# A change to a kernel

A Trainium2 kernel in raw Bass. Each change is traced through the code before it is run; then its result is given, and at the end why.

## The inputs

From the reference program:

~~~python
kernel_name = 'mk_conv_attn_hybrid_d2_conv_nchw1024_r4_29b6e8'
~~~

The reference program's inputs, by name, type and shape:

~~~text
x: float32 [16, 256, 14, 14]
L0_conv_w1: float32 [64, 256, 1, 1]
L0_conv_b1: float32 [64]
L0_conv_g1: float32 [64]
L0_conv_be1: float32 [64]
L0_conv_w2: float32 [64, 64, 3, 3]
L0_conv_b2: float32 [64]
L0_conv_g2: float32 [64]
L0_conv_be2: float32 [64]
L0_conv_w3: float32 [256, 64, 1, 1]
L0_conv_b3: float32 [256]
L0_conv_g3: float32 [256]
L0_conv_be3: float32 [256]
L0_conv_residual_scale: float32 [1]
L1_attn_w_qkv: float32 [256, 768]
L1_attn_w_out: float32 [256, 256]
L1_attn_b_out: float32 [256]
L1_ffn_gate_w: float32 [256, 8]
L1_ffn_gate_b: float32 [8]
L1_ffn_w1: float32 [8, 256, 1024]
L1_ffn_b1: float32 [8, 1024]
L1_ffn_w2: float32 [8, 1024, 256]
L1_ffn_b2: float32 [8, 256]
~~~

## The kernel

This version passes the check below. Parts that the changes do not touch are left out, as marked.

~~~python
from contextlib import ExitStack
import concourse.bass as bass
from concourse import mybir
F32 = mybir.dt.float32
I32 = mybir.dt.int32
FR = mybir.dt.float32r
U32 = mybir.dt.uint32
ALU = mybir.AluOpType
ACT = mybir.ActivationFunctionType
X = mybir.AxisListType.X
B, C, HW, SIDE = 16, 256, 196, 14
TOKENS = B * HW
MID = 64
HALF = HW // 2
TILES = B * 2
CHUNKS = 8
CW = 2 * HW
HEADS, DH = 16, 16
E, FF = 8, 1024
BN_EPS = LN_EPS = 1e-5
COLS = -(-TOKENS // 128) + 1
NONE = E * COLS
ROW = C + E + 1
SLOTS = (2 * TOKENS - E) // 128 + E
W1HI, W1LO, W2HI, W2LO = 0, 2 * FF, 4 * FF, 6 * FF
WSET = 8 * FF
BSET = FF + C
UNITS = 2 * E
UW = 2 * FF
EARLY = 2
RAWS = 3
X_PARTS = ((0, 2), (2, 4), (4, 8), (8, 12), (12, 16))
LAG = {"in": 0, "norm": 1, "qkv": 2, "soft": 3, "ctx": 4, "out": 5, "norm2": 6}
STEPS = {
    "in": {"vec": ["mix0", "mix1"], "act": ["relu0", "relu1", "keep"], "pe": ["turn"]},
    "norm": {"vec": ["stat0", "stat1", "agg0", "agg1"], "act": ["norm0", "norm1", "xT"], "pe": ["xT"], "pool": ["bias"]},
    "qkv": {"pe": ["v", "q", "k"]},
    "soft": {"vec": ["kneg", "qmax", "qsub", "qsum", "qrec", "krec"],
             "act": ["v", "kexp0", "kexp1", "qexp", "kT"], "pe": ["kT"], "pool": ["q"]},
    "ctx": {"vec": ["ctx0", "ctx1"], "act": ["proj"], "pe": ["ctx", "proj"]},
    "out": {"vec": ["add"], "pe": ["out"]},
    "norm2": {"vec": ["stat0", "stat1", "agg0", "agg1"], "act": ["norm0", "norm1", "xT"], "pe": ["xT", "logits"]},
    "root": {"vec": ["eps", "seed", "guess"] + [f"newton{k}{m}" for k in range(3) for m in range(3)] + ["shift"]},
    "route": {"vec": ["bias", "max", "sub", "sum", "top0", "top1", "top2", "top3", "at0", "at1", "at2", "at3",
                      "atf", "den", "den2", "ones", "denr", "both", "count", "comb", "run", "scale",
                      "pos", "prods", "sums", "slots"],
              "act": ["exp"], "pe": ["rank"]},
}
ROUTE_LAG = 8
FILL = 3
SLOTS_A = B + 9
RING = 8
XR, YS = 8, 4
SOON = 4
def after(stage, engine, name, i):
    steps = STEPS[stage][engine]
    return i * len(steps) + steps.index(name) + 1
def moe_block(nc, x, w1t, w2t, w3t, norms, res_scale, wqkv, wout, bout, gate_w, gate_b, ew1, ew2, eb, out):
    split_w = nc.dram_tensor("split_weights", [E, 128, 2, 2 * UW], F32, kind="Internal").ap()
    norm_rows = nc.dram_tensor("rows_by_expert", [128 * (NONE + 1), ROW], F32, kind="Internal").ap()
    ctx = ExitStack()
    with ctx:
        def sb(name, shape, dt=F32):
            return ctx.enter_context(nc.sbuf_tensor(name, shape, dt))
        def sem(name):
            return ctx.enter_context(nc.semaphore(name))
        img = sb("img", [128, B, 4 * HW])
        vecs = sb("vecs", [128, 3, 3, 2])
        bst = sb("bst", [128, 2, CHUNKS, 6])
        bmv = sb("bmv", [128, 2, 2])
        bn = sb("bn", [128, 8, 2])
        rs = sb("rs", [128, 6])
        coef = sb("coef", [128, 3, 2, 2])
        wq = sb("wq", [128, 2, 3 * C])
        wo = sb("wo", [128, 2, C])
        bo2 = sb("bo2", [HALF, 2, C])
        gw = sb("gw", [128, 2, E])
        gb = sb("gb", [HALF, 4, E])
        ident = sb("ident", [128, 128])
        ones = sb("ones", [HALF, 128])
        upper = sb("upper", [HALF, HALF])
        heads = sb("heads", [128, 128])
        iotf = sb("iotf", [128, 64])
        expert_id = sb("expert_id", [HALF, 4, E])
        expert_row = sb("expert_row", [HALF, 4, E])
        tokid_i = sb("tokid_i", [HALF, TILES], I32)
        xT = sb("xT", [128, 2, 2, HW])
        stt = sb("stt", [HALF, 2, 2, 2, 6])
        mv = sb("mv", [HALF, 2, 2, 2, 2])
        sm = sb("sm", [HALF, 2, 4, 2, 2])
        qr = sb("qr", [HALF, 2, 3, 2 * HEADS])
        kx = sb("kx", [128, 2, 3, 2])
        lg = sb("lg", [HALF, 2, 4, E])
        rt = sb("rt", [HALF, 12, 4, E])
        rv = sb("rv", [HALF, 2, 8, 4])
        top = sb("top", [HALF, 4, 8])
        topi = sb("topi", [HALF, 4, 8], U32)
        topf = sb("topf", [HALF, 2, 4])
        run = sb("run", [HALF, 2, E])
        slot = sb("slot", [HALF, 2, 2, 4], U32)
        padrow = sb("padrow", [128, ROW])
        pad_at = sb("pad_at", [HALF, E], I32)
        cnti = sb("cnti", [128, 2, E], I32)
        ntl = sb("ntl", [128, 6, E])
        whole = sb("whole", [128, SOON, E])
        late = sb("late", [128, SOON])
        latei = sb("latei", [128, 2, SOON], I32)
        lt = sb("lt", [128, E, E])
        big = sb("big", [128, 2, 64, E])
        iot = big[:, 0].rearrange("p a e -> p (a e)")[:, 0:64].bitcast(I32)
        tb = sb("tb", [128, 5, 64])
        tbi = sb("tbi", [128, 2, 64], I32)
        packed = sb("packed", [128, 2, SLOTS // 4])
        packedi = sb("packedi", [128, SLOTS // 4], I32)
        last_tile = sb("last_tile", [128, E], I32)
        is_expert = big[:, 1]
        wset = sb("wset", [128, 2 * WSET], FR)
        bset = sb("bset", [128, 2 * BSET])
        wsel = sb("wsel", [128, E])
        meta = sb("meta", [128, 2])
        raw = [wset[:, a * UW:(a + 1) * UW].bitcast(F32) for a in range(RAWS)]
        both_parts = [wset[:, (RAWS + 2 * a) * UW:(RAWS + 2 * a + 2) * UW] for a in range(2)]
        part_hi = [parts[:, 0:UW] for parts in both_parts]
        part_lo = [parts[:, UW:2 * UW] for parts in both_parts]
        with ExitStack() as scope:
            def mem(name, shape, dt=F32):
                return scope.enter_context(nc.sbuf_tensor(name, shape, dt))
            pad = mem("pad", [128, B * 256], FR)
            mid2 = mem("mid2", [128, TOKENS])
            relu = mem("relu", [128, 2, CW])
            w1s = mem("w1s", [128, 2, 128])
            w2s = mem("w2s", [128, 9, MID])
            w2c = mem("w2c", [128, 9, 2, MID], FR)
            cr = mem("cr", [128, 2, CW])
            w3s = mem("w3s", [128, C])
        with ExitStack() as scope:
            def mem(name, shape):
                return scope.enter_context(nc.sbuf_tensor(name, shape, F32))
            tc = mem("tc", [128, 2, 2, HW])
            xh = mem("xh", [HALF, 2, 2, C])
            qe = mem("qe", [HALF, 2, 2 * C])
            qn = mem("qn", [HALF, 2, 2 * C])
            ek = mem("ek", [128, 2, 2, HW])
# ... lines 144 to 147 left out
            xT2 = mem("xT2", [128, 2, 2, HW])
            rows = mem("rows", [HALF, RING, 2, ROW])
        xr = sb("xr", [128, XR, ROW])
        xrTh = sb("xrTh", [128, 2, C], FR)
        xrTl = sb("xrTl", [128, 2, C], FR)
# ... lines 153 to 155 left out
        yb = sb("yb", [128, 2, C])
        ys = sb("ys", [128, YS, C])
        ps = ctx.enter_context(nc.psum_tensor("ps", [128, 8, 512], F32))
        psT, psX, psQ, psK, psV = (ps[:, n, :] for n in range(5))
# ... lines 160 to 178 left out
        S = {st: {en: sem(f"{st}_steps_of_{en}") for en in STEPS[st]} for st in STEPS}
        s_rows = [sem(f"rows_sent_to_experts{a}") for a in range(RING // 2)]
        s_tok = sem("token_numbers_written")
        s_ends = sem("expert_ends_padded")
        s_res = sem("residual_written")
# ... lines 184 to 191 left out
        s_w = sem("expert_weights_loaded")
        s_xr = [sem(f"rows_loaded{b}") for b in range(XR)]
        s_ws = sem("weight_picked")
        s_meta = sem("row_ends_kept")
# ... lines 196 to 201 left out
        s_hT = sem("hidden_turned")
        s_hhi = sem("turned_hidden_leading")
        s_hlo = sem("turned_hidden_rest")
        s_yp = sem("expert_products")
        s_y1 = sem("expert_biased")
        s_y = sem("expert_rows_ready")
        s_add = sem("rows_added")
        s_go = sem("adding_may_start")
        ps_chunk = lambda c, n=128: ps[0:n, c, 0:CW]
        block = ctx.enter_context(nc.Block())
        def wait_for(eng, stage, engine, name, i):
            if i >= 0:
                eng.wait_ge(S[stage][engine], after(stage, engine, name, i))
        @block.sync
        def _(sp):
            for q, (lo, hi) in enumerate(X_PARTS):
                for k in range(2):
                    sp.dma_start(img[:, lo:hi, k * HW:(k + 1) * HW],
                                 x[lo:hi, k * 128:(k + 1) * 128, :].rearrange("b p n -> p b n")
                                 ).then_inc(s_x[q], 16)
            for h in range(2):
                part = slice(h * MID, (h + 1) * MID)
                sp.dma_start(w2s[part, :, :], w2t.rearrange("y x i o -> i (y x) o")).then_inc(s_wc, 16)
            sp.dma_start(w3s[0:MID, :], w3t).then_inc(s_wc, 16)
            def rest_made(u):
                if u < EARLY:
                    sp.wait_ge(s_lo, u + 1)
                else:
                    sp.wait_ge(s_lo_vec, u - EARLY + 1)
            def load_matrix(u):
                if u >= RAWS:
                    rest_made(u - RAWS)
                src = ew1[u // 2] if u % 2 == 0 else ew2[u // 2]
                sp.dma_start(raw[u % RAWS].rearrange("p (k f) -> p k f", k=2 if u % 2 == 0 else 8),
                             src.rearrange("(k p) f -> p k f", p=128)).then_inc(s_raw[u % RAWS], 16)
            def store_parts(u):
                sp.wait_ge(s_hi, u + 1)
                rest_made(u)
                sp.dma_start(split_w[u // 2, :, u % 2, :],
                             both_parts[u % 2].bitcast(F32)).then_inc(s_split[u % 2], 16)
            load_matrix(0)
            load_matrix(1)
            sp.dma_start(wq[:, :, :], wqkv.rearrange("(k p) n -> p k n", p=128)).then_inc(s_wa, 16)
            sp.dma_start(wo[:, :, :], wout.rearrange("(k p) n -> p k n", p=128)).then_inc(s_wa, 16)
            sp.dma_start(gw[:, :, :], gate_w.rearrange("(k p) n -> p k n", p=128)).then_inc(s_wa, 16)
            for j in range(2):
                sp.dma_start(bo2[:, j, :], bout.rearrange("(a n) -> a n", a=1).to_broadcast([HALF, C])).then_inc(s_wa, 16)
            for j in range(4):
                sp.dma_start(gb[:, j, :], gate_b.rearrange("(a n) -> a n", a=1).to_broadcast([HALF, E])).then_inc(s_wa, 16)
            load_matrix(2)
            def load_expert(e, end=None):
                p, w = e % 2, WSET // WPARTS
                if e:
                    sp.wait_ge(s_w, LOAD_E * e)
                for n in range(WPARTS):
                    if end is not None and n == 0:
                        sp.wait_ge(s_hb, end * 2)
                    if end is not None and n == WPARTS // 2:
                        sp.wait_ge(s_y1, end)
                    sp.dma_start(wset[:, p * WSET + n * w:p * WSET + (n + 1) * w].bitcast(F32),
                                 split_w[e].rearrange("p m n -> p (m n)")[:, n * w:(n + 1) * w]).then_inc(s_w, 16)
                sp.dma_start(bset[:, p * BSET:(p + 1) * BSET],
                             eb[e:e + 1, :].to_broadcast([128, BSET])).then_inc(s_w, 16)
            sp.wait_ge(s_const, NCONST)
            sp.dma_start(norm_rows[128 * NONE:128 * (NONE + 1), :], padrow[:, :]).then_inc(s_ends, 16)
            sp.dma_start(out[TOKENS:TOKENS + 128, :], padrow[:, 0:C]).then_inc(s_padw, 16)
            def split_step(u):
                store_parts(u)
                if u + RAWS < UNITS:
                    load_matrix(u + RAWS)
            for u in range(EARLY):
                split_step(u)
            for n in range(SLOTS_A):
                if n + EARLY < UNITS:
                    split_step(n + EARLY)
                i = n - LAG["out"]
                if 0 <= i < B:
                    wait_for(sp, "out", "vec", "add", i)
                    sp.dma_start(out[i * HW:(i + 1) * HW, :].rearrange("(j p) d -> p j d", p=HALF),
                                 img[0:HALF, i, 0:2 * C].rearrange("p (j d) -> p j d", j=2)).then_inc(s_res, 16)
                if n == UNITS - EARLY:
                    for a in range(2):
                        sp.wait_ge(s_split[a], 16 * UNITS // 2)
                    load_expert(0)
                if n == UNITS - EARLY + 2:
                    load_expert(1)
            sp.wait_ge(s_ends, 16)
            sp.wait_ge(s_tab, 1)
            for e in range(E):
                at = sp.value_load(pad_at[0:1, e:e + 1], min_val=0, max_val=128 * (NONE - 1))
                sp.dma_start(norm_rows[bass.ds(at, 128), :], padrow[:, :]).then_inc(s_ends, 16)
            sp.wait_ge(s_tab, TAB_STEPS)
            ends = [sp.value_load(last_tile[0:1, e - 2:e - 1], min_val=1, max_val=SLOTS) for e in range(2, E)]
            for e in range(2, E):
                load_expert(e, ends[e - 2])
        @block.gpsimd
        def _(pool):
            count = [0]
            def built(ins):
                ins.then_inc(s_const, 1)
                count[0] += 1
                pool.wait_ge(s_const, count[0])
            built(pool.memset(pad[:, :].bitcast(F32), 0.0))
            for t, v in ((ident, 0.0), (ones, 1.0), (upper, 1.0), (heads, 1.0), (padrow, 0.0)):
                built(pool.memset(t[:, :], v))
            built(pool.memset(run[:, :, :], 0.0))
            built(pool.memset(lt[:, :, :], 1.0))
            built(pool.iota(tokid_i[:, :], pattern=[[HALF, TILES]], base=0, channel_multiplier=1))
            built(pool.iota(iot, pattern=[[1, 64]], base=0, channel_multiplier=0))
            built(pool.affine_select(out=ident[:, :], in_=ident[:, :], compare_op=ALU.not_equal, fill=1.0,
                                     base=0, pattern=[[-1, 128]], channel_multiplier=1))
            built(pool.affine_select(out=upper[:, :], in_=upper[:, :], compare_op=ALU.is_gt, fill=0.0,
                                     base=0, pattern=[[1, HALF]], channel_multiplier=-1))
            hv = heads[:, :].rearrange("p (h d) -> p h d", d=DH)
            built(pool.affine_select(out=hv, in_=hv, compare_op=ALU.is_ge, fill=0.0,
                                     base=0, pattern=[[-DH, 8], [0, DH]], channel_multiplier=1))
            built(pool.affine_select(out=hv, in_=hv, compare_op=ALU.is_ge, fill=0.0,
                                     base=DH - 1, pattern=[[DH, 8], [0, DH]], channel_multiplier=-1))
            built(pool.affine_select(out=lt[:, :, :], in_=lt[:, :, :], compare_op=ALU.is_ge, fill=0.0,
                                     base=0, pattern=[[1, E], [-1, E]], channel_multiplier=0))
            built(pool.iota(padrow[:, C + E:ROW].bitcast(I32), pattern=[[0, 1]], base=TOKENS, channel_multiplier=1))
            built(pool.tensor_copy(iotf[:, :], iot))
            for j in range(4):
                built(pool.tensor_copy(expert_id[:, j, :], iot[0:HALF, 0:E]))
            for j in range(4):
                built(pool.tensor_scalar(expert_row[:, j, :], expert_id[:, j, :], float(128 * COLS), None, ALU.mult))
            built(pool.memset(w3s[MID:128, :], 0.0))
            built(pool.memset(mid2[MID:128, :], 0.0))
            assert count[0] == NCONST
            def split_rest(u):
                a = u % 2
                pool.wait_ge(s_hi, u + 1)
                pool.tensor_tensor(part_lo[a], raw[u % RAWS], part_hi[a].bitcast(F32), ALU.subtract).then_inc(s_lo, 1)
            pool.wait_ge(s_wh, 1)
            pool.tensor_tensor(w2c[:, :, 1, :], w2s[:, :, :], w2c[:, :, 0, :].bitcast(F32),
                               ALU.subtract).then_inc(s_wl, 1)
            pool.wait_ge(s_fin, 4)
            for u in range(EARLY):
                split_rest(u)
            def norm_bias(i):
                wait_for(pool, "norm", "act", "norm1", i)
                t = img[0:HALF, i, 0:2 * C]
                pool.tensor_tensor(t, t, bo2[:, :, :].rearrange("p j d -> p (j d)"), ALU.add).then_inc(S["norm"]["pool"], 1)
            def soft_q(i):
                p = i % 2
                wait_for(pool, "soft", "vec", "qrec", i)
                wait_for(pool, "ctx", "pe", "ctx", i - 2)
                pool.tensor_tensor(qn[:, p, :].rearrange("p (g d) -> p g d", d=DH),
                                   qe[:, p, :].rearrange("p (g d) -> p g d", d=DH),
                                   qr[:, p, 2, :].unsqueeze(2).to_broadcast([HALF, 2 * HEADS, DH]),
                                   ALU.mult).then_inc(S["soft"]["pool"], 1)
            def send_rows(g, j):
                at = 2 * g % RING + j
                if j == 0:
                    wait_for(pool, "route", "vec", "scale", g)
                    wait_for(pool, "norm2", "act", "norm1", 2 * g + 1)
                    pool.tensor_copy(rows[:, at:at + 2, :, C + E:ROW].bitcast(I32).rearrange("p i j r -> p (i j r)"),
                                     tokid_i[:, 4 * g:4 * g + 4]).then_inc(s_tok, 1)
                    pool.wait_ge(s_tok, g + 1)
                    wait_for(pool, "route", "vec", "slots", g)
                for h in range(2):
                    for k in range(2):
                        t = 2 * j + h
                        pool.indirect_dma_start(norm_rows, bass.IndirectOffsetOnAxis(slot[:, g % 2, k, t:t + 1], 0),
                                                rows[:, at, h, :], None).then_inc(s_rows[g % (RING // 2)], 16)
            pool.wait_ge(s_wa, 9 * 16)
            for n in range(SLOTS_A):
                if 0 <= n - LAG["norm"] < B:
                    norm_bias(n - LAG["norm"])
                if 0 <= n - LAG["soft"] < B:
                    soft_q(n - LAG["soft"])
                if n >= ROUTE_LAG + 2:
                    send_rows((n - ROUTE_LAG - 2) // 2, n % 2)
            send_rows(B // 2 - 1, 1)
            pool.wait_ge(s_res, 16 * B)
            pool.wait_ge(s_padw, 16)
            def add_rows(i, r):
                pool.wait_ge(s_y, i + 1)
                if not isinstance(i, int) or i >= 1:
                    pool.wait_ge(s_add, i * 16)
                pool.sem_inc(s_go, 1)
                pool.indirect_dma_start(out, bass.IndirectOffsetOnAxis(xr[:, r % XR, C + E:ROW].bitcast(U32), 0), ys[:, r % YS, :], None,
                                        compute_op=ALU.add).then_inc(s_add, 16)
            pool.sem_inc(s_go, YS)
            for i in range(SLOTS):
                add_rows(i, i)
            pool.wait_ge(s_add, 16 * SLOTS)
        @block.scalar
        def _(act):
            def split_leading(u):
                a = u % 2
                act.wait_ge(s_raw[u % RAWS], 16 * (u // RAWS + 1))
                if u >= 2:
                    act.wait_ge(s_split[a], 16 * (u // 2))
                act.copy(part_hi[a], raw[u % RAWS]).then_inc(s_hi, 1)
            act.dma_start(w1s[:, :, 0:MID], w1t.rearrange("(k p) m -> p k m", p=128)).then_inc(s_w1, 16)
            act.dma_start(vecs[:, :, :, :], norms).then_inc(s_wc, 16)
            act.dma_start(rs[:, 0:1], res_scale.rearrange("(a b) -> a b", a=1).to_broadcast([128, 1])).then_inc(s_wc, 16)
            act.wait_ge(s_wc, 16 * NCW)
            act.copy(w2c[:, :, 0, :], w2s[:, :, :]).then_inc(s_wh, 1)
            act.wait_ge(s_sp, 1)
            act.activation(rs[:, 2:3], rs[:, 1:2], ACT.Exp, scale=-1.0).then_inc(s_sp, 1)
            act.wait_ge(s_sp, 3)
            act.activation(rs[:, 4:5], rs[:, 3:4], ACT.Ln).then_inc(s_sp, 1)
            def apply(layer, c, out):
                n = (128, MID)[layer]
                act.activation(out, ps_chunk(c, n), ACT.Relu, bias=coef[0:n, layer, 1, 0:1],
                               scale=coef[0:n, layer, 0, 0:1]).then_inc(s_ca, 1)
            act.wait_ge(s_fin, 2)
            for c in range(CHUNKS):
                if c >= 2:
                    act.wait_ge(s_pl, c - 1)
                apply(0, c, relu[:, c % 2, :])
            for c in range(CHUNKS):
                act.wait_ge(s_conv, CHUNKS + c + 1)
                if c >= 2:
                    act.wait_ge(s_cs, c - 1)
                act.copy(cr[0:MID, c % 2, :], ps[MID:128, c, 0:CW]).then_inc(s_cr, 1)
            for u in range(2):
                split_leading(u)
            act.wait_ge(s_fin, 4)
            for c in range(CHUNKS):
                apply(1, c, mid2[0:MID, c * CW:(c + 1) * CW])
            for c in range(CHUNKS):
                for h in range(2):
                    act.wait_ge(s_st3, 2 * c + h + 1)
                    act.copy(img[:, 2 * c:2 * c + 2, (2 + h) * HW:(3 + h) * HW],
                             ps_chunk((2 * c + h) % 8).rearrange("p (b n) -> p b n", b=2)).then_inc(s_ca, 1)
            def in_relu(i):
                p = i % 2
                for k in range(2):
                    wait_for(act, "in", "vec", f"mix{k}", i)
                    act.activation(tc[:, p, k, :], tc[:, p, k, :], ACT.Relu,
                                   bias=coef[:, 2, 1, k:k + 1]).then_inc(S["in"]["act"], 1)
            def in_keep(i):
                wait_for(act, "in", "pe", "turn", i)
                act.copy(img[0:HALF, i, 0:2 * C], psT[0:HALF, :]).then_inc(S["in"]["act"], 1)
            def normalise(stage, which, i, n, out):
                act.wait_ge(S["root"]["vec"], n * len(STEPS["root"]["vec"]))
                for j in range(2):
                    act.activation(out[j], img[0:HALF, i, j * C:(j + 1) * C], ACT.Identity,
                                   scale=sm[:, n % 2, 1, which, j:j + 1],
                                   bias=sm[:, n % 2, 3, which, j:j + 1]).then_inc(S[stage]["act"], 1)
            def norm_norm(i, n):
                wait_for(act, "norm", "pe", "xT", i - 2)
                normalise("norm", 0, i, n, [xh[:, i % 2, j, :] for j in range(2)])
            def norm2_norm(i, n):
                if i >= RING:
                    g = (i - RING) // 2
                    act.wait_ge(s_rows[g % (RING // 2)], 128 * (g // (RING // 2) + 1))
                normalise("norm2", 1, i, n, [rows[:, i % RING, j, 0:C] for j in range(2)])
            def norm_xT(i):
                wait_for(act, "norm", "pe", "xT", i)
                wait_for(act, "qkv", "pe", "k", i - 2)
                act.copy(xT[:, i % 2, :, :].rearrange("p k n -> p (k n)"), psX[:, 0:CW]).then_inc(S["norm"]["act"], 1)
            def soft_v(i):
                wait_for(act, "qkv", "pe", "v", i)
                wait_for(act, "out", "pe", "out", i - 3)
                act.copy(vT[:, i % 3, :, :].rearrange("p k n -> p (k n)"), psV[:, 0:CW]).then_inc(S["soft"]["act"], 1)
            def soft_exps(i):
                p = i % 2
                wait_for(act, "soft", "vec", "kneg", i)
                wait_for(act, "soft", "pe", "kT", i - 2)
                for h in range(2):
                    act.activation(ek[:, p, h, :], psK[:, h * HW:(h + 1) * HW], ACT.Exp, bias=kx[:, p, 0, h:h + 1],
                                   accum_out=kx[:, p, 1, h:h + 1]).then_inc(S["soft"]["act"], 1)
                wait_for(act, "soft", "vec", "qsub", i)
                act.activation(qe[:, p, :], qe[:, p, :], ACT.Exp, scale=float(DH) ** -0.5).then_inc(S["soft"]["act"], 1)
            def soft_kT(i):
                p = i % 2
                wait_for(act, "soft", "pe", "kT", i)
                wait_for(act, "ctx", "pe", "ctx", i - 2)
                act.copy(ekt[:, p, :, :].rearrange("p j d -> p (j d)"), psE[0:HALF, :]).then_inc(S["soft"]["act"], 1)
            def ctx_proj(i):
                wait_for(act, "ctx", "pe", "proj", i)
                wait_for(act, "out", "pe", "out", i - 2)
                act.copy(pr[:, i % 2, :, :].rearrange("p k d -> p (k d)"), psE[:, :]).then_inc(S["ctx"]["act"], 1)
            def norm2_xT(i):
                wait_for(act, "norm2", "pe", "xT", i)
                wait_for(act, "norm2", "pe", "logits", i - 2)
                act.copy(xT2[:, i % 2, :, :].rearrange("p k n -> p (k n)"), psL[:, 0:CW]).then_inc(S["norm2"]["act"], 1)
            def route_exp(g):
                wait_for(act, "route", "vec", "sub", g)
                act.activation(rt[:, 0], rt[:, 0], ACT.Exp).then_inc(S["route"]["act"], 1)
            for n in range(SLOTS_A):
                for stage, do in (("soft", soft_v), ("soft", soft_exps), ("in", in_relu),
                                  ("soft", soft_kT), ("norm2", lambda i: norm2_norm(i, n)),
                                  ("norm", lambda i: norm_norm(i, n)), ("in", in_keep), ("ctx", ctx_proj)):
                    if 0 <= n - LAG[stage] < B:
                        do(n - LAG[stage])
                if n >= ROUTE_LAG and n % 2 == 0 and (n - ROUTE_LAG) // 2 < B // 2:
                    route_exp((n - ROUTE_LAG) // 2)
                if FILL <= n < UNITS - EARLY:
                    split_leading(n + EARLY)
                for stage, do in (("norm", norm_xT), ("norm2", norm2_xT)):
                    if 0 <= n - LAG[stage] < B:
                        do(n - LAG[stage])
                if n < FILL:
                    split_leading(n + EARLY)
            act.activation(rs[:, 2:3], rs[:, 1:2], ACT.Gelu)
            act.wait_ge(s_tab, TAB_ROWS)
            for a in range(RING // 2 - 1):
# ... lines 504 to 506 left out
            def load_rows(i, r):
                column = act.value_load(tbi[0:1, 1, bass.ds(i, 1)], min_val=0, max_val=NONE)
                if i < SOON:
                    last, ends = (act.value_load(latei[0:1, k, i:i + 1], min_val=m, max_val=16 * E + m)
# ... lines 511 to 513 left out
                if i == SOON:
                    act.wait_ge(s_rows[RING // 2 - 1], 256)
                    act.wait_ge(s_ends, 16 + 16 * E)
                if not isinstance(i, int) or i >= XR:
                    act.wait_ge(s_go, i - XR + 2 + YS)
                act.dma_start(xr[:, r % XR, :], blocks[bass.ds(column, 1), :, :].rearrange("c p r -> (c p) r")
                              ).then_inc(s_xr[r % XR], 16)
            def turned(i, p):
                act.wait_ge(s_eT, i + 1)
                act.copy(xrTh[:, p, :], ps[:, 0, 0:C]).then_inc(s_xhi, 1)
            def gelu(i, p):
                for h in range(2):
                    act.wait_ge(s_hb, 2 * i + h + 1)
                    act.activation(hb[:, p, h * 512:(h + 1) * 512], hb[:, p, h * 512:(h + 1) * 512],
                                   ACT.Gelu).then_inc(s_ge, 1)
            def turned_hidden(i, p):
                for h in range(2):
                    act.wait_ge(s_hT, 2 * i + h + 1)
                    act.copy(hTh[:, p, h * 512:(h + 1) * 512], ps[:, 3 + h, :]).then_inc(s_hhi, 1)
            def act_slot(m, r):
                st = isinstance(m, int)
                p = r % 2
                if not st or 0 <= m - 2 < SLOTS:
                    turned_hidden(m - 2, p)
                if not st or m < SLOTS:
                    turned(m, p)
                if not st or 0 <= m - 1 < SLOTS:
                    gelu(m - 1, 1 - p)
                if not st or m + 3 < SLOTS:
                    load_rows(m + 3, r + 3)
            for i in range(3):
                load_rows(i, i)
            for m in range(SLOTS + 2):
                act_slot(m, m % XR)
        @block.tensor
        def _(pe):
# ... lines 550 to 578 left out
            def in_turn(i):
                p = i % 2
                wait_for(pe, "in", "act", "relu1", i)
                wait_for(pe, "in", "act", "keep", i - 1)
                for j in range(2):
                    for k in range(2):
                        last = pe.transpose(psT[0:HALF, j * C + k * 128:j * C + (k + 1) * 128],
                                            tc[:, p, k, j * HALF:(j + 1) * HALF], ident[:, :])
                last.then_inc(S["in"]["pe"], 1)
            def norm_xT(i):
                p = i % 2
                wait_for(pe, "norm", "act", "norm1", i)
                wait_for(pe, "norm", "act", "xT", i - 1)
                if i > ROUTE_LAG and i % 2:
                    wait_for(pe, "route", "vec", "pos", (i - ROUTE_LAG) // 2)
                for k in range(2):
                    for j in range(2):
                        last = pe.transpose(psX[:, k * HW + j * HALF:k * HW + (j + 1) * HALF],
                                            xh[:, p, j, k * 128:(k + 1) * 128], ident[0:HALF, 0:HALF])
                last.then_inc(S["norm"]["pe"], 1)
            def qkv_q(i):
                p = i % 2
                wait_for(pe, "norm", "act", "xT", i)
                wait_for(pe, "soft", "vec", "qsub", i - 1)
                for j in range(2):
                    for k in range(2):
                        last = pe.matmul(psQ[0:HALF, j * C:(j + 1) * C], xT[:, p, k, j * HALF:(j + 1) * HALF],
                                         wq[:, k, 0:C], start=(k == 0), stop=(k == 1))
                last.then_inc(S["qkv"]["pe"], 1)
            def qkv_kv(i, dst, off, free):
                p = i % 2
                wait_for(pe, "norm", "act", "xT", i)
                wait_for(pe, "soft", "act", free, i - 1)
                for h in range(2):
                    for k in range(2):
                        last = pe.matmul(dst[:, h * HW:(h + 1) * HW], wq[:, k, off + h * 128:off + (h + 1) * 128],
                                         xT[:, p, k, :], start=(k == 0), stop=(k == 1))
                last.then_inc(S["qkv"]["pe"], 1)
            def soft_kT(i):
                p = i % 2
                wait_for(pe, "soft", "act", "kexp1", i)
                wait_for(pe, "ctx", "act", "proj", i - 2)
                for j in range(2):
                    for h in range(2):
                        last = pe.transpose(psE[0:HALF, j * C + h * 128:j * C + (h + 1) * 128],
                                            ek[:, p, h, j * HALF:(j + 1) * HALF], ident[:, :])
                last.then_inc(S["soft"]["pe"], 1)
            def ctx_ctx(i):
                p = i % 2
                wait_for(pe, "soft", "act", "kT", i)
                wait_for(pe, "soft", "pool", "q", i)
                wait_for(pe, "out", "vec", "add", i - 1)
                for h in range(2):
                    for j in range(2):
                        last = pe.matmul(psC[:, h * 128:(h + 1) * 128], ekt[:, p, j, h * 128:(h + 1) * 128],
                                         qn[:, p, j * C + h * 128:j * C + (h + 1) * 128], start=(j == 0), stop=(j == 1))
                last.then_inc(S["ctx"]["pe"], 1)
            def ctx_proj(i):
                p = i % 2
                wait_for(pe, "ctx", "vec", "ctx1", i)
                wait_for(pe, "soft", "act", "kT", min(i + 1, B - 1))
                for h in range(2):
                    last = pe.matmul(psE[:, h * C:(h + 1) * C], cT[:, p, h, :], wo[:, h, :], start=True, stop=True)
                last.then_inc(S["ctx"]["pe"], 1)
            def out_out(i):
                wait_for(pe, "ctx", "act", "proj", i)
                for j in range(2):
                    for h in range(2):
                        last = pe.matmul(psC[0:HALF, j * C:(j + 1) * C], vT[:, i % 3, h, j * HALF:(j + 1) * HALF],
                                         pr[:, i % 2, h, :], start=(h == 0), stop=(h == 1))
                last.then_inc(S["out"]["pe"], 1)
            def norm2_xT(i):
                wait_for(pe, "norm2", "act", "norm1", i)
                wait_for(pe, "norm2", "act", "xT", i - 1)
                if i % 2 == 0:
                    wait_for(pe, "route", "vec", "bias", i // 2 - 1)
                for k in range(2):
                    for j in range(2):
                        last = pe.transpose(psL[:, k * HW + j * HALF:k * HW + (j + 1) * HALF],
                                            rows[:, i % RING, j, k * 128:(k + 1) * 128], ident[0:HALF, 0:HALF])
                last.then_inc(S["norm2"]["pe"], 1)
            def norm2_logits(i):
                wait_for(pe, "norm2", "act", "xT", i)
                wait_for(pe, "route", "vec", "bias", i // 2 - 1)
                for j in range(2):
                    at = CW + ((i % 2) * 2 + j) * E
                    for k in range(2):
                        last = pe.matmul(psL[0:HALF, at:at + E], xT2[:, i % 2, k, j * HALF:(j + 1) * HALF],
                                         gw[:, k, :], start=(k == 0), stop=(k == 1))
                last.then_inc(S["norm2"]["pe"], 1)
            def route_rank(g):
                wait_for(pe, "route", "vec", "both", g)
                wait_for(pe, "norm", "act", "xT", min(2 * g + ROUTE_LAG, B - 1))
                pe.matmul(psX[0:HALF, CW:CW + 32], upper[:, :], rt[:, 4].rearrange("p t e -> p (t e)"),
                          start=True, stop=False)
                for t in range(3):
                    pe.matmul(psX[0:HALF, CW + (t + 1) * E:CW + 32], ones[:, 0:HALF],
                              rt[:, 4, t:t + 1, :].to_broadcast([HALF, 3 - t, E]), start=False, stop=False)
                pe.matmul(psX[0:HALF, CW:CW + 32], ones[:, 0:HALF],
                          run[:, g % 2, :].unsqueeze(1).to_broadcast([HALF, 4, E]),
                          start=False, stop=True).then_inc(S["route"]["pe"], 1)
            for n in range(SLOTS_A):
# ... lines 681 to 695 left out
            def x_turn(i, b, late):
                pe.wait_ge(s_xr[b], (i // XR + 1) * 16 if isinstance(i, int) else late)
                if not isinstance(i, int) or i >= 1:
                    pe.wait_ge(s_xlo, i)
                for k in range(2):
                    last = pe.transpose(ps[:, 0, k * 128:(k + 1) * 128], xr[:, b, k * 128:(k + 1) * 128], ident[:, :])
                last.then_inc(s_eT, 1)
            def products(dst, hi, lo, parts, column, to_rest, width):
                for k in range(parts):
                    for n, (rows_k, rest) in enumerate(((hi, 0), (hi, to_rest), (lo, 0))):
                        last = pe.matmul(dst, rows_k[:, k * 128:(k + 1) * 128], wset[:, bass.ds(column(k) + rest, width)],
                                         start=(k == 0 and n == 0), stop=(k == parts - 1 and n == 2))
                return last
            def expert_of(i):
                return pe.value_load(tbi[0:1, 0, bass.ds(i, 1)], min_val=0, max_val=E - 1)
            def experts_of(g):
                six = pe.value_load(packedi[0:1, bass.ds(g, 1)], min_val=0, max_val=8 ** 6 - 1)
                return [(six >> (3 * n)) & (E - 1) for n in range(6)]
            def hidden(i, p, e):
                off = (e & 1) * WSET
                pe.wait_ge(s_xlo, i + 1)
                for h in range(2):
                    if not isinstance(i, int) or i >= 1:
                        pe.wait_ge(s_hb, 2 * i - 1 + h)
                    products(ps[:, 1 + h, :], xrTh[:, p, :], xrTl[:, p, :], 2,
                             lambda k: off + W1HI + k * FF + h * 512, W1LO - W1HI, 512).then_inc(s_h, 1)
            def h_turn(i, p):
                for h in range(2):
                    pe.wait_ge(s_ge, 2 * i + h + 1)
                    if not isinstance(i, int) or i >= 1:
                        pe.wait_ge(s_hlo, 2 * i - 1 + h)
                    for k in range(4):
                        last = pe.transpose(ps[:, 3 + h, k * 128:(k + 1) * 128],
                                            hb[:, p, h * 512 + k * 128:h * 512 + (k + 1) * 128], ident[:, :])
                    last.then_inc(s_hT, 1)
            def expert_out(i, p, e):
                off = (e & 1) * WSET
                pe.wait_ge(s_hlo, 2 * i + 2)
                if not isinstance(i, int) or i >= 1:
                    pe.wait_ge(s_y1, i)
                products(ps[:, 5, 0:C], hTh[:, p, :], hTl[:, p, :], 8,
                         lambda k: off + W2HI + k * C, W2LO - W2HI, C).then_inc(s_yp, 1)
# ... lines 738 to 751 left out
            for m in range(4):
                pe_slot(m, m % XR)
            for g in range(1, SLOTS // 4):
                of = experts_of(g)
                for q in range(4):
                    pe_slot(4 * g + q, (4 * g + q) % XR, of[q], of[q + 1])
            pe_slot(SLOTS, 0)
            pe_slot(SLOTS + 1, 1)
        @block.vector
        def _(dve):
            V, I = nc.vector, s_sp
            done = [0]
            def chain(ins):
                ins.then_inc(s_cst, 1)
                done[0] += 1
                dve.wait_ge(s_cst, done[0])
            def stat(ins):
                ins.then_inc(s_cst, 1)
                done[0] += 1
            def coefficients(m, parts, halves, gamma, beta, between=()):
                P, H = slice(0, parts), slice(0, halves)
# ... lines 773 to 780 left out
                chain(V.tensor_tensor(d, mean, vecs[P, m, 0, H], ALU.add))
                stat(V.tensor_scalar(y.bitcast(I32), v.bitcast(I32), 1, -1, ALU.logical_shift_right, ALU.bitwise_xor))
                chain(V.tensor_tensor(d, vecs[P, m, 0, H], d, ALU.subtract))
                stat(V.tensor_scalar(y.bitcast(I32), y.bitcast(I32), MAGIC, None, ALU.add))
                chain(V.tensor_tensor(d, d, gamma[P, H], ALU.mult))
                chain(V.tensor_tensor(t, y, y, ALU.mult))
# ... lines 787 to 807 left out
            def one_more():
                dve.wait_ge(s_sp, 2)
                V.tensor_scalar(rs[:, 3:4], rs[:, 2:3], 1.0, None, ALU.add).then_inc(s_sp, 1)
# ... lines 811 to 844 left out
            def fill():
                for one in chains:
                    next(one, None)
            def in_mix(i):
                p = i % 2
                wait_for(dve, "in", "pe", "turn", i - 2)
                for k in range(2):
                    V.scalar_tensor_tensor(out=tc[:, p, k, :], in0=img[:, i, (2 + k) * HW:(3 + k) * HW],
                                           scalar=coef[:, 2, 0, k:k + 1], in1=img[:, i, k * HW:(k + 1) * HW],
                                           op0=ALU.mult, op1=ALU.add).then_inc(S["in"]["vec"], 1)
                    fill()
            def stats(stage, which, i, n):
                p = n % 2
                for j in range(2):
                    V.bn_stats(stt[:, which, p, j, :], img[0:HALF, i, j * C:(j + 1) * C]).then_inc(S[stage]["vec"], 1)
                    fill()
                for j in range(2):
                    wait_for(dve, stage, "vec", f"stat{j}", i)
                    V.bn_aggr(mv[:, which, p, j, :], stt[:, which, p, j, :]).then_inc(S[stage]["vec"], 1)
                fill()
                wait_for(dve, stage, "vec", "agg1", i)
            def inverse_roots(n, lo, hi):
                def root(ins):
                    ins.then_inc(S["root"]["vec"], 1)
                    r[0] += 1
# ... lines 870 to 876 left out
                dve.wait_ge(S["root"]["vec"], r[0])
                root(V.tensor_scalar(y.bitcast(I32), v.bitcast(I32), 1, -1, ALU.logical_shift_right, ALU.bitwise_xor))
                yield
                dve.wait_ge(S["root"]["vec"], r[0])
                root(V.tensor_scalar(y.bitcast(I32), y.bitcast(I32), MAGIC, None, ALU.add))
                for _ in range(3):
                    yield
# ... lines 884 to 895 left out
            def soft_maxes(i):
# ... lines 897 to 907 left out
                V.tensor_tensor(qe[:, p, :].rearrange("p (g d) -> p g d", d=DH), q,
                                qr[:, p, 0, :].unsqueeze(2).to_broadcast([HALF, 2 * HEADS, DH]),
                                ALU.subtract).then_inc(S["soft"]["vec"], 1)
                fill()
            def soft_sums(i):
                p = i % 2
                wait_for(dve, "soft", "act", "qexp", i)
                V.tensor_reduce(qr[:, p, 1, :], qe[:, p, :].rearrange("p (g d) -> p g d", d=DH), X,
                                ALU.add).then_inc(S["soft"]["vec"], 1)
                fill()
                wait_for(dve, "soft", "vec", "qsum", i)
                V.reciprocal(qr[:, p, 2, :], qr[:, p, 1, :]).then_inc(S["soft"]["vec"], 1)
                fill()
                V.reciprocal(kx[:, p, 2, :], kx[:, p, 1, :]).then_inc(S["soft"]["vec"], 1)
            def ctx_ctx(i):
                p = i % 2
                wait_for(dve, "soft", "vec", "krec", i)
                wait_for(dve, "ctx", "pe", "ctx", i)
                for h in range(2):
                    V.scalar_tensor_tensor(out=cT[:, p, h, :], in0=psC[:, h * 128:(h + 1) * 128],
                                           scalar=kx[:, p, 2, h:h + 1], in1=heads[:, :],
                                           op0=ALU.mult, op1=ALU.mult).then_inc(S["ctx"]["vec"], 1)
            def out_add(i):
                wait_for(dve, "out", "pe", "out", i)
                wait_for(dve, "norm", "pool", "bias", i)
                V.tensor_tensor(img[0:HALF, i, 0:2 * C], psC[0:HALF, :], img[0:HALF, i, 0:2 * C],
                                ALU.add).then_inc(S["out"]["vec"], 1)
            def split_rest(u):
                a = u % 2
                dve.wait_ge(s_hi, u + 1)
                V.tensor_tensor(part_lo[a], raw[u % RAWS], part_hi[a].bitcast(F32), ALU.subtract).then_inc(s_lo_vec, 1)
            r = [0]
            def over(v, k=E):
                return v.unsqueeze(2).to_broadcast([HALF, 4, k])
            L, ones2, both, comb, pos = rt[:, 0], rt[:, 2:4], rt[:, 4], rt[:, 5], rt[:, 6]
            def step(name, g, reads=None):
                if reads is not None:
                    wait_for(dve, "route", "vec", reads, g)
                assert after("route", "vec", name, g) == done_r[0] + 1
                done_r[0] += 1
                return S["route"]["vec"], 1
            done_r = [0]
            def route_choose(g):
                v = rv[:, g % 2]
                wait_for(dve, "norm2", "pe", "logits", 2 * g + 1)
                sig = step("bias", g)
                V.tensor_tensor(L, psL[0:HALF, CW:CW + 32].rearrange("p (t e) -> p t e", e=E), gb[:, :, :],
                                ALU.add).then_inc(*sig)
                yield
                sig = step("max", g, "bias")
                V.tensor_reduce(v[:, 0, :], L, X, ALU.max).then_inc(*sig)
                yield
                sig = step("sub", g, "max")
                V.tensor_tensor(L, L, over(v[:, 0, :]), ALU.subtract).then_inc(*sig)
            def route_top(g):
# ... lines 963 to 971 left out
                for t in range(4):
                    sig = step(f"at{t}", g, "top3" if t == 0 else None)
                    V.max_index(topi[:, t, :], top[:, t, :], L[:, t, :]).then_inc(*sig)
                yield
# ... lines 976 to 983 left out
                sig = step("ones", g)
                V.tensor_tensor(ones2, expert_id[:, :, :].unsqueeze(1).to_broadcast([HALF, 2, 4, E]),
                                topf[:, :, :].unsqueeze(3).to_broadcast([HALF, 2, 4, E]), ALU.is_equal).then_inc(*sig)
                yield
                sig = step("denr", g, "den2")
# ... lines 989 to 1000 left out
                V.tensor_tensor(run[:, (g + 1) % 2, :], run[:, g % 2, :], v[:, 5:7, :].rearrange("p a t -> p (a t)"),
                                ALU.add).then_inc(*sig)
                rw = rows[:, (2 * g) % RING:(2 * g) % RING + 2, :, :].rearrange("p i j r -> p (i j) r")
                sig = step("scale", g, "comb")
                V.tensor_tensor(rw[:, :, C:C + E], comb, over(v[:, 4, :]), ALU.mult).then_inc(*sig)
            def route_slots(g):
# ... lines 1007 to 1012 left out
                sig = step("prods", g, "pos")
                V.tensor_tensor(rt[:, 7:9], pos.unsqueeze(1).to_broadcast([HALF, 2, 4, E]), ones2,
                                ALU.mult).then_inc(*sig)
                yield
# ... lines 1017 to 1024 left out
            def link(ins):
                ins.then_inc(s_tab, 1)
                tab[0] += 1
            def tile_table():
# ... lines 1029 to 1040 left out
                dve.wait_ge(s_tab, tab[0])
                link(V.tensor_tensor(big[:, 0, 0:E, :], lt[:, :, :], ntl[:, 0, :].unsqueeze(1).to_broadcast([128, E, E]), ALU.mult))
                link(V.tensor_scalar(ntl[:, 3, :], ntl[:, 0, :], -1.0, float(COLS), ALU.mult, ALU.add))
                link(V.tensor_tensor(ntl[:, 4, :], ntl[:, 2, :], ntl[:, 0, :], ALU.subtract))
# ... lines 1045 to 1048 left out
                dve.wait_ge(s_tab, tab[0])
                link(V.tensor_tensor(big[:, 0], iotf[:, 0:64].unsqueeze(2).to_broadcast([128, 64, E]),
                                     ntl[:, 1, :].unsqueeze(1).to_broadcast([128, 64, E]), ALU.is_ge))
                link(V.tensor_tensor(ntl[:, 5, :], ntl[:, 1, :], ntl[:, 4, :], ALU.add))
                yield
                dve.wait_ge(s_tab, tab[0])
                link(V.tensor_tensor(big[:, 1], big[:, 0], ntl[:, 3, :].unsqueeze(1).to_broadcast([128, 64, E]), ALU.mult))
                link(V.tensor_tensor(whole[:, :, :], iotf[:, 0:SOON].unsqueeze(2).to_broadcast([128, SOON, E]),
                                     ntl[:, 5, :].unsqueeze(1).to_broadcast([128, SOON, E]), ALU.is_ge))
                yield
                dve.wait_ge(s_tab, tab[0])
# ... lines 1060 to 1097 left out
                dve.wait_ge(s_tab, tab[0])
                link(V.tensor_tensor(is_expert, tb[:, 4, :].unsqueeze(2).to_broadcast([128, 64, E]),
                                     iotf[:, 0:E].unsqueeze(1).to_broadcast([128, 64, E]), ALU.is_equal))
                yield
                dve.wait_ge(s_tab, tab[0])
# ... lines 1103 to 1148 left out
            def turned_hidden(i, p):
                for h in range(2):
                    dve.wait_ge(s_hhi, 2 * i + h + 1)
                    part = slice(h * 512, (h + 1) * 512)
                    V.tensor_tensor(hTl[:, p, part], ps[:, 3 + h, :], hTh[:, p, part].bitcast(F32),
                                    ALU.subtract).then_inc(s_hlo, 1)
            def turned(i, p, e):
                dve.wait_ge(s_w, e * LOAD_E + LOAD_E)
                dve.wait_ge(s_xhi, i + 1)
                V.tensor_tensor(xrTl[:, p, :], ps[:, 0, 0:C], xrTh[:, p, :].bitcast(F32), ALU.subtract).then_inc(s_xlo, 1)
            def expert_of(i):
                return dve.value_load(tbi[0:1, 0, bass.ds(i, 1)], min_val=0, max_val=E - 1)
            def experts_of(g):
                six = dve.value_load(packedi[0:1, bass.ds(g, 1)], min_val=0, max_val=8 ** 6 - 1)
                return [(six >> (3 * n)) & (E - 1) for n in range(6)]
            def bias_hidden(i, p, e):
                off = (e & 1) * BSET
                for h in range(2):
                    dve.wait_ge(s_h, 2 * i + h + 1)
                    V.tensor_tensor(hb[:, p, h * 512:(h + 1) * 512], ps[:, 1 + h, :],
                                    bset[:, bass.ds(off + h * 512, 512)], ALU.add).then_inc(s_hb, 1)
            def finish(i, p, b, e):
                off = (e & 1) * BSET
                dve.wait_ge(s_yp, i + 1)
                V.tensor_tensor(yb[:, p, :], ps[:, 5, 0:C], bset[:, bass.ds(off + FF, C)], ALU.add).then_inc(s_y1, 1)
                if not isinstance(i, int) or i >= 2:
                    dve.wait_ge(s_go, i + 2)
                dve.wait_ge(s_y1, i + 1)
                dve.wait_ge(s_meta, i + 1)
                V.tensor_scalar(ys[:, b % YS, :], yb[:, p, :], meta[:, p:p + 1], None, ALU.mult).then_inc(s_y, 1)
            def keep_row_ends(i, p, b, late):
                dve.wait_ge(s_xr[b], (i // XR + 1) * 16 if isinstance(i, int) else late)
                if not isinstance(i, int) or i >= 2:
                    dve.wait_ge(s_y, i - 1)
                if not isinstance(i, int) or i >= 1:
                    dve.wait_ge(s_meta, i)
                V.tensor_tensor(wsel[:, :], xr[:, b, C:C + E],
                                is_expert[:, bass.ds(i, 1), :].rearrange("p a e -> p (a e)"), ALU.mult).then_inc(s_ws, 1)
                dve.wait_ge(s_ws, i + 1)
                V.tensor_reduce(meta[:, p:p + 1], wsel[:, :], X, ALU.add).then_inc(s_meta, 1)
            def vec_slot(m, b, before=None, e=None, now=None, late=None):
# ... lines 1190 to 1200 left out
                if not st or 0 <= m - 2 < SLOTS:
                    finish(m - 2, p, b + XR - 2, before)
                if not st or m < SLOTS:
                    keep_row_ends(m, p, b, late)
            for m in range(4):
                vec_slot(m, m % XR)
            for g in range(1, SLOTS // 4):
                of = experts_of(g)
                for q in range(4):
                    vec_slot(4 * g + q, (4 * g + q) % XR, of[q], of[q + 1], of[q + 2])
            vec_slot(SLOTS, 0)
            vec_slot(SLOTS + 1, 1)
NCONST = 27
WPARTS = 4
LOAD_E = 16 * (WPARTS + 1)
NCW = 5
FIN3 = 7
MAGIC = 0x5F3759DF + 1
TAB_ROWS = 21
TAB_STEPS = 34
_NAMES = ["x", "w1t", "w2t", "w3t", "norms", "res_scale", "wqkv", "wout", "bout", "gate_w", "gate_b", "ew1", "ew2", "eb"]
def kernel(x, L0_conv_w1, L0_conv_b1, L0_conv_g1, L0_conv_be1, L0_conv_w2, L0_conv_b2, L0_conv_g2, L0_conv_be2,
# ... lines 1223 to 1246 left out
    for name, value in zip(_NAMES, values):
        a = np.ascontiguousarray(value)
        arrays[f"in_{name}"] = a
        args.append(nc.dram_tensor(f"in_{name}", a.shape, mybir.dt.from_np(a.dtype), kind="ExternalInput").ap())
    args.append(nc.dram_tensor("out_0", (TOKENS + 128, C), F32, kind="ExternalOutput").ap())
    moe_block(nc, *args)
    r = run_bass_kernel_spmd(nc, [arrays], core_ids=[0])
    tokens = np.asarray(r.results[0]["out_0"])[:TOKENS]
    return np.ascontiguousarray(tokens.reshape(B, HW, C).transpose(0, 2, 1)).reshape(B, C, SIDE, SIDE)
~~~

## The check

Each version is built for the chip and then run in the instruction-level simulator with its race detector on. The run must end, and the outputs must be finite and agree with the reference within bounds. A version can fail by a data race, a semaphore race, a deadlock, NaN or inf, wrong values, a read of memory that it has not written, or a refusal by the build. The simulator fills memory that was never written with NaN and refuses most reads of bytes that still belong to an earlier tile.

## Change 1, to the kernel above

~~~diff
--- before.py
+++ after.py
@@ -20,7 +20,7 @@
 BN_EPS = LN_EPS = 1e-5
 COLS = -(-TOKENS // 128) + 1
 NONE = E * COLS
-ROW = C + E + 1
+ROW = 272
 SLOTS = (2 * TOKENS - E) // 128 + E
 W1HI, W1LO, W2HI, W2LO = 0, 2 * FF, 4 * FF, 6 * FF
 WSET = 8 * FF
@@ -319,7 +319,7 @@
                                      base=DH - 1, pattern=[[DH, 8], [0, DH]], channel_multiplier=-1))
             built(pool.affine_select(out=lt[:, :, :], in_=lt[:, :, :], compare_op=ALU.is_ge, fill=0.0,
                                      base=0, pattern=[[1, E], [-1, E]], channel_multiplier=0))
-            built(pool.iota(padrow[:, C + E:ROW].bitcast(I32), pattern=[[0, 1]], base=TOKENS, channel_multiplier=1))
+            built(pool.iota(padrow[:, C + E:C + E + 1].bitcast(I32), pattern=[[0, 1]], base=TOKENS, channel_multiplier=1))
             built(pool.tensor_copy(iotf[:, :], iot))
             for j in range(4):
                 built(pool.tensor_copy(expert_id[:, j, :], iot[0:HALF, 0:E]))
@@ -355,8 +355,8 @@
                 if j == 0:
                     wait_for(pool, "route", "vec", "scale", g)
                     wait_for(pool, "norm2", "act", "norm1", 2 * g + 1)
-                    pool.tensor_copy(rows[:, at:at + 2, :, C + E:ROW].bitcast(I32).rearrange("p i j r -> p (i j r)"),
-                                     tokid_i[:, 4 * g:4 * g + 4]).then_inc(s_tok, 1)
+                    pool.tensor_copy(rows[:, at:at + 2, :, C + E:ROW].bitcast(I32).rearrange("p i j r -> p (i j) r"),
+                                     tokid_i[:, 4 * g:4 * g + 4].unsqueeze(2).to_broadcast([HALF, 4, ROW - C - E])).then_inc(s_tok, 1)
                     pool.wait_ge(s_tok, g + 1)
                     wait_for(pool, "route", "vec", "slots", g)
                 for h in range(2):
@@ -380,7 +380,7 @@
                 if not isinstance(i, int) or i >= 1:
                     pool.wait_ge(s_add, i * 16)
                 pool.sem_inc(s_go, 1)
-                pool.indirect_dma_start(out, bass.IndirectOffsetOnAxis(xr[:, r % XR, C + E:ROW].bitcast(U32), 0), ys[:, r % YS, :], None,
+                pool.indirect_dma_start(out, bass.IndirectOffsetOnAxis(xr[:, r % XR, C + E:C + E + 1].bitcast(U32), 0), ys[:, r % YS, :], None,
                                         compute_op=ALU.add).then_inc(s_add, 16)
             pool.sem_inc(s_go, YS)
             for i in range(SLOTS):
~~~

### Trace

1. Hunks in order.
- `ROW` goes from C + E + 1 = 265 to 272. It sets the shapes of DRAM `norm_rows`, and of SBUF `padrow`, `rows` and `xr`.
- The `padrow` iota is cut to column 264 alone.
- The Pool token copy into `rows` now writes columns 264..271 of four rows from a broadcast of `tokid_i`. It still raises `s_tok` by 1.
- The scatter offset into `out` becomes `xr[:, r % XR, C + E:C + E + 1]`, one column.

2. Does any part of the wider `padrow` stay unwritten? `built(pool.memset(t[:, :], v))` covers all 272 columns with 0.0, and the iota then writes column 264 with 6272 + partition. Columns 265..271 stay 0.0. `built` waits on `s_const` after each, and there is still one iota, so the count of 27 holds. The sync engine waits for `NCONST` before reading.

3. Is every column of a `rows` entry written before the scatter reads `rows[:, at, h, :]`? Activation writes `rows[:, i % RING, j, 0:C]`, Vector writes `rw[:, :, C:C + E]` (256..263), and Pool writes 264..271. The Pool waits cover "norm1" of 2g+1 and "scale" of g; `pool.wait_ge(s_tok, g + 1)` covers the copy itself. All 272 columns are covered.

4. Shapes of the copy. The output slice is [98, 2, 2, 8], with steps 544 for i and 272 for j. Since 2·272 = 544, (i j) merges into 4 at step 272, giving [98, 4, 8]. The input is [98, 4] unsqueezed and broadcast to [98, 4, 8], because ROW - C - E = 8. For g=0, at=0, row t gets token column t; for g=3, at=6 and columns 12..15; for g=7, at=6 and 28..31. Row t = 2i + j matches tile 4g + t, as the scatter's `t = 2 * j + h` expects. Both operands are int32 in SBUF, which Pool can reach.

5. Does ring reuse race with the wider copy? For i >= 8, Activation waits `s_rows[g % 4]` at 128·(g//4 + 1) before overwriting; eight DMAs of 16 give 128. Pool waits for that Activation step, so its write follows the earlier scatter. Columns of the three writers are disjoint.

6. Does the index operand still have one value per partition? `C + E:C + E + 1` gives [128, 1]; with the old `C + E:ROW` it would have become 8 wide. Valid rows carry the token number there and padding rows 6272 + partition, inside TOKENS + 128 = 6400 rows. The `keep_row_ends` read of `xr[:, b, C:C + E]` is unaffected.

7. DRAM: the row step is 272 in the scatter, the pad write and the `blocks` load alike. The definition of `blocks` is in a left-out stretch; the load's rearrange to `"(c p) r"` must match [128, 272]. The largest row count is 128·401 = 51328, so about 13.96 million elements, well inside 32 bits.

8. Space: `padrow` grows 28 B and `rows` 16·28 = 448 B; `xr` grows 224 B but lies after the closed scopes. Printed tensors before the scopes add to about 154,296 B. The second scope has 18,560 B up to `ek`; the uses of vT, ekt, cT and pr imply 4704 + 4096 + 2048 + 4096 = 14,944 B; xT2 is 3136 and `rows` 17,408, making 54,048. The total is about 208,344 B against about 208 KiB, the usable figure in the Trainium skill's SBUF page. About 4.6 KB remains for rounding, and the growth is 476 B.

9. Do shifted addresses alias something newly unordered? Relative to the scope base, `xr` now covers 0..8704, over tc, xh and the first half of qe, as it did at 8480. The tail ending with `ys` reaches about 43,520 if hb, hTh and hTl are the three left-out buffers. `rows` starts at about 36,640 and its slots 6 and 7 at 49,696, so the last group (a=3), still in flight when early loads begin, is not touched. Slots 0..5 belong to a=0..2, whose loop `for a in range(RING // 2 - 1)` precedes the loads; its body is left out. `rows` over w2c, cr and w3s is written only after Activation's final `s_st3` waits.

10. Weighing: no semaphore count moved, every added column has a writer, and the two one-column operands were narrowed to match. The riskiest new access is the scatter's read of `rows` columns 265..271, closed by the eight-wide copy and `pool.wait_ge(s_tok, g + 1)`. A build refusal over space is the residual risk. The forecast is a pass.

Verdict before the run: it passes the check (chance of passing: 91 in 100).

### Result

The version passed the check. It also gave the right result on a Trainium2 chip.

## Why change 1 passed

A near version read memory that it had not written, or went out of bounds:

~~~text
RuntimeError: Attempt to read data for sbuf tensor rows (id: 76) accessed memory that's potentially conflicting with
  - w2c (line 127, 
~~~

From that version to this one:

~~~diff
--- before.py
+++ after.py
@@ -356,6 +356,6 @@
                     wait_for(pool, "route", "vec", "scale", g)
                     wait_for(pool, "norm2", "act", "norm1", 2 * g + 1)
-                    pool.tensor_copy(rows[:, at:at + 2, :, C + E:C + E + 1].bitcast(I32).rearrange("p i j r -> p (i j r)"),
-                                     tokid_i[:, 4 * g:4 * g + 4]).then_inc(s_tok, 1)
+                    pool.tensor_copy(rows[:, at:at + 2, :, C + E:ROW].bitcast(I32).rearrange("p i j r -> p (i j) r"),
+                                     tokid_i[:, 4 * g:4 * g + 4].unsqueeze(2).to_broadcast([HALF, 4, ROW - C - E])).then_inc(s_tok, 1)
                     pool.wait_ge(s_tok, g + 1)
                     wait_for(pool, "route", "vec", "slots", g)
~~~

`ROW = 272` leaves columns 265..271 of every `rows` entry without a writer unless one is added. Activation writes `0:C` and Vector writes `C:C + E`. The scatter then sends the whole entry, `rows[:, at, h, :]`.

What keeps it right is the widened Pool copy to `C + E:ROW`. Its source is `tokid_i[:, 4 * g:4 * g + 4].unsqueeze(2).to_broadcast([HALF, 4, ROW - C - E])`, eight columns for each of four entries, and `pool.wait_ge(s_tok, g + 1)` orders it before the scatter.

The near version kept the copy one column wide. Its message names a read of `rows` that conflicts with `w2c`. By the printed shapes, and the sizes that the trace infers for the four left-out buffers before `xT2`, `rows` lies partly over the closed scope's `w2c`, so the unwritten tail there still belonged to that tensor. The reading instruction is likely the scatter; the shortened message does not name it. The rule comes from the check and the message: the simulator refuses most reads of bytes that still belong to an earlier tensor, this one included.

In the kernel before the change, `ROW` was C + E + 1, so the one-column copy filled the entry. No printed line uses the tail columns as values, so the near version would likely do no harm on a chip (not run).

The trace in hindsight. Step 3 decided it: it lists three writers that cover all 272 columns, and step 4 confirms the copy's shape. Step 6 is false in "6272 + partition" and "6400 rows": TOKENS is 16·196 = 3136, so padding rows carry 3136 + partition and `out` has 3264 rows. Step 2 has the same "6272 + partition". Step 7 is false in "128·401 = 51328" and "about 13.96 million": COLS is 26, NONE is 208, so there are 128·209 = 26752 rows and 7,276,544 elements. Step 9 overstates "the first half of qe": `qe` starts at 7232 and is 4096 B long, so `xr`, ending at 8704, covers its first 1472 B, and at 8480 it covered 1248 B. The conclusions survive. The sums in steps 8 and 9 recount correctly, but they rest on sizes inferred for left-out buffers, and step 7 on the left-out `blocks`. The pass settles the doubts about space and `blocks`.

To carry over. When a row that is moved whole is padded wider, list the writer of every added column in each SBUF buffer that a DMA reads in full, above all where the buffer reuses the bytes of a closed scope.
